# A change to a kernel

A Trainium2 kernel in Tile for eight cores. Each change is traced through the code before it is run; then its result is given, and at the end why.

## The inputs

From the reference program:

~~~python
kernel_name = 'mk_adaln_d1_jaxref_r8_e8062f'
~~~

The reference program's inputs, by name, type and shape, before any split over the cores:

~~~text
L0_attn_src: bfloat16 [4, 1024, 128]
L0_attn_ln1_g: bfloat16 [128]
L0_attn_ln1_b: bfloat16 [128]
L0_attn_ln2_g: bfloat16 [128]
L0_attn_ln2_b: bfloat16 [128]
L0_attn_W1: bfloat16 [128, 512]
L0_attn_b1: bfloat16 [512]
L0_attn_W2: bfloat16 [512, 128]
L0_attn_b2: bfloat16 [128]
L0_ffn_gate_w: bfloat16 [8, 128]
L0_ffn_w1: bfloat16 [8, 512, 128]
L0_ffn_b1: bfloat16 [8, 512]
L0_ffn_w2: bfloat16 [8, 128, 512]
L0_ffn_b2: bfloat16 [8, 128]
L0_ffn_sw1: bfloat16 [512, 128]
L0_ffn_sb1: bfloat16 [512]
L0_ffn_sw2: bfloat16 [128, 512]
L0_ffn_sb2: bfloat16 [128]
L0_c: bfloat16 [4, 128]
L0_wmod: bfloat16 [128, 768]
~~~

## The kernel

This version passes the check below.

~~~python
import numpy as np
import ml_dtypes
from concourse import bass, mybir
from concourse.libnrt import (
    PhysicalAddress,
    get_dma_mask_from_physical,
    logical_to_physical_core_id,
)
BF = mybir.dt.bfloat16
F32 = mybir.dt.float32
I32 = mybir.dt.int32
ACT = mybir.ActivationFunctionType
OP = mybir.AluOpType
AX = mybir.AxisListType
ET = mybir.EngineType
def input_shard_spec():
    return {
        "L0_attn_src": (("core_a", "core_b"), None, None),
        "L0_c": (("core_a", "core_b"), None),
    }
def _consts():
    ident = np.eye(128, dtype=np.float32)
    a = np.arange(128)[:, None]
    b = np.arange(64)[None, :]
    band = ((b <= a) & (a <= b + 64)).astype(np.float32)
    perm = np.zeros((2, 128, 128), np.float32)
    nsum = np.zeros((2, 128, 128), np.float32)
    for t in range(2):
        for gg in range(2):
            for r in range(32):
                perm[t, 32 * (2 * t + gg) + r, 64 * gg + r] = 1.0
            for i in range(4):
                head = 4 * (2 * t + gg) + i
                nsum[t, 8 * head : 8 * head + 8, 64 * gg + 32 + i] = -1.0
    mean = np.eye(128, dtype=np.float32)
    mean[127, :] = -1.0
    mean[:, 127] = 0.0
    wide = np.concatenate([ident, band, -1.0e30 * (1.0 - band), perm[0], perm[1], nsum[0], nsum[1], mean], axis=1)
    r = np.arange(128)
    cols = np.zeros((128, 12), np.float32)
    for gg in range(2):
        for i in range(4):
            q = r - 64 * gg
            cols[:, 4 * gg + i] = ((q >= 8 * i) & (q < 8 * i + 8)) | (q == 32 + i)
    q = r % 64
    cols[:, 8] = q < 32
    cols[:, 9] = (q >= 32) & (q < 36)
    cols[:, 10] = r < 127
    cols[:, 11] = r == 127
    par = np.zeros((2, 128, 10), np.float32)
    for h in range(2):
        t = 64 * np.arange(8)[None, :] + np.arange(128)[:, None]
        ok = (t >= 32) & (t < 544)
        if h == 1:
            ok |= t < 32
        else:
            ok |= t >= 544
        par[h, :, :8] = ok
        par[h, :, 8] = h
        par[h, :, 9] = 1 - h
    wide = np.concatenate([wide.astype(ml_dtypes.bfloat16), cols.view(ml_dtypes.bfloat16)], axis=1)
    return wide, par.reshape(256, 10)
def kernel(tc, ins, outs):
    nc = tc.nc
    V, S, G, T, Y = nc.vector, nc.scalar, nc.gpsimd, nc.tensor, nc.sync
    out = outs[0]
    wide_np, par_np = _consts()
    wide_d = nc.inline_tensor(wide_np, name="k_wide")
    par_d = nc.inline_tensor(par_np, name="k_par")
    x = ins["L0_attn_src"].rearrange("b s d -> (b s) d")
    pid = V.partition_id()
    hb = pid % 2
    with (
        tc.sbuf_pool(name="sb", bufs=1) as sb,
        tc.psum_pool(name="ps", bufs=1) as ps,
    ):
        BUFS = {"big": 2, "hd": 2, "o": 1, "y": 1, "tp0": 1, "tp1": 1}
        def bank(shape, tag, dt=F32):
            return ps.tile(shape, dt, name="ps_" + tag, tag=tag, bufs=BUFS[tag])
        def tp_tile(h, shape):
            return bank(shape, "tp%d" % h, BF)
        xm = sb.tile([128, 4, 128], BF, name="xm")
        xa = sb.tile([128, 8, 128], BF, name="xa")
        xh = sb.tile([64, 128], BF, name="xh")
        par2 = sb.tile([128, 2, 10], F32, name="par2")
        par = sb.tile([128, 10], F32, name="par")
        wide = sb.tile([128, 920], BF, name="wide")
        kc = sb.tile([128, 10], F32, name="kc")
        onec = sb.tile([128, 1], BF, name="onec")
        SEL = sb.tile([128, 2, 2, 128], BF, name="SEL")
        ccol = sb.tile([128, 1], BF, name="ccol")
        wmod = sb.tile([128, 768], BF, name="wmod")
        rst = sb.tile([14, 128], BF, name="rst")
        bflat = sb.tile([1, 9, 512], BF, name="bflat")
        e127 = sb.tile([1, 128], BF, name="e127")
        b2a = sb.tile([9, 128], BF, name="b2a")
        b2r = sb.tile([1, 128], BF, name="b2r")
        g2b = sb.tile([128, 2, 128], BF, name="g2b")
        W1 = sb.tile([128, 512], BF, name="W1")
        W2 = sb.tile([128, 4, 128], BF, name="W2")
        w1T = sb.tile([128, 9, 512], BF, name="w1T")
        w2T = sb.tile([128, 4, 9, 128], BF, name="w2T")
        every = sb.tile([128, 7, 2, 2, 128], BF, name="every")
        G.memset(kc[:, 0:1], float(np.exp(-1.0)))
        G.memset(kc[:, 1:2], 1e-5)
        G.memset(kc[:, 2:4], -0.5)
        for k, v in enumerate((1.0, 0.0, 1.0, 0.0, 1.44, 0.09)):
            G.memset(kc[:, 4 + k : 5 + k], v)
        G.memset(onec[:], 1.0)
        G.memset(e127[:], 0.0)
        G.memset(e127[:, 127:128], 1.0)
        G.memset(SEL[:], 0.0)
        S.preload_act_table_set("natural_log_exp_and_others")
        def row(name):
            return ins[name].rearrange("(a d) -> a d", a=1)
        Y.dma_start(out=xa[:], in_=x.rearrange("(i p) d -> p i d", p=128))
        Y.dma_start(out=xh[:], in_=x[480:544, :])
        Y.dma_start(out=par2[:], in_=par_d.rearrange("(h p) n -> p h n", h=2))
        S.dma_start(out=ccol[:], in_=ins["L0_c"].rearrange("a (p o) -> p (a o)", o=1))
        S.dma_start(out=wmod[:], in_=ins["L0_wmod"][:, :])
        S.dma_start(out=wide[:], in_=wide_d[:, :])
        def load_w1(lo, hi):
            src = ins["L0_ffn_sw1"][:, :] if lo == 8 else ins["L0_ffn_w1"][lo:hi].rearrange("e f d -> (e f) d")
            Y.dma_start_transpose(out=w1T[:, lo:hi, :].rearrange("p e f -> p (e f)").unsqueeze(1), in_=src)
        def load_w2(lo, hi):
            src = ins["L0_ffn_sw2"][:, :] if lo == 8 else ins["L0_ffn_w2"][lo:hi].rearrange("e d f -> (e d) f")
            Y.dma_start_transpose(out=w2T[:, :, lo:hi, :].rearrange("p c e d -> p c (e d)"), in_=src)
        load_w1(8, 9)
        Y.dma_start(out=bflat[:, 8, :], in_=row("L0_ffn_sb1"))
        Y.dma_start(out=bflat[:, 0:8, :], in_=ins["L0_ffn_b1"].rearrange("(a e) f -> a e f", a=1))
        load_w1(0, 2)
        load_w2(8, 9)
        Y.dma_start(out=g2b[:, 0, :], in_=ins["L0_attn_ln2_g"][:].partition_broadcast(128))
        Y.dma_start(out=g2b[:, 1, :], in_=ins["L0_attn_ln2_b"][:].partition_broadcast(128))
        Y.dma_start(out=b2a[0:8, :], in_=ins["L0_ffn_b2"][:, :])
        Y.dma_start(out=b2a[8:9, :], in_=row("L0_ffn_sb2"))
        Y.dma_start(out=b2r[:], in_=row("L0_attn_b2"))
        Y.dma_start(out=rst[0:1, :], in_=row("L0_attn_ln1_g"))
        Y.dma_start(out=rst[1:2, :], in_=row("L0_attn_ln1_b"))
        Y.dma_start(out=rst[2:10, :], in_=ins["L0_ffn_gate_w"][:, :])
        Y.dma_start(out=rst[10:14, :], in_=ins["L0_attn_b1"].rearrange("(c p) -> c p", p=128))
        Y.dma_start(out=W1[:], in_=ins["L0_attn_W1"][:, :])
        Y.dma_start(out=W2[:], in_=ins["L0_attn_W2"].rearrange("(c p) d -> p c d", p=128))
        load_w2(0, 2)
        load_w1(2, 8)
        load_w2(2, 8)
        cols = wide[:, 896:920].bitcast(F32)
        mean = wide[:, 768:896]
        ident = wide[:, 0:128]
        band = wide[:, 128:192]
        negb = wide[:, 192:256]
        perm = [wide[:, 256:384], wide[:, 384:512]]
        nsum = [wide[:, 512:640], wide[:, 640:768]]
        def rstd(out_, var):
            S.activation(out=out_, in_=var, func=ACT.Ln, bias=kc[0 : out_.shape[0], 1:2])
            S.activation(out=out_, in_=out_, func=ACT.Exp, scale=-0.5)
        def stats(mv, src, name):
            p = src.shape[0]
            st = sb.tile([128, 6], F32, name=name)
            V.bn_stats(out=st[0:p, :], in_=src)
            V.bn_aggr(out=mv, in_=st[0:p, :])
        th = sb.tile([128, 1], F32, name="th")
        sil = sb.tile([128, 3], BF, name="sil")
        mv1 = sb.tile([128, 5, 2], F32, name="mv1")
        rs1 = sb.tile([128, 5], F32, name="rs1")
        nm1 = sb.tile([128, 5], F32, name="nm1")
        st1 = sb.tile([128, 5, 6], F32, name="st1")
        xn = sb.tile([128, 4, 128], BF, name="xn")
        xnh = sb.tile([64, 128], BF, name="xnh")
        cs = sb.tile([128, 4], F32, name="cs")
        halo = sb.tile([128, 2, 2], F32, name="halo")
        lim = sb.tile([128, 2], F32, name="lim")
        okb = sb.tile([128, 2], BF, name="okb")
        oki = sb.tile([1, 1], I32, name="oki")
        hT = [sb.tile([128, 320], BF, name="hT%d" % h) for h in range(2)]
        sq = [sb.tile([128, 256], BF, name="sq%d" % h) for h in range(2)]
        rows = sb.tile([128, 2, 128], F32, name="rows")
        arow = sb.tile([128, 2, 128], F32, name="arow")
        G.tensor_tensor(out=th[:], in0=kc[:, 0:1], in1=ccol[:], op=OP.pow)
        with tc.manual_schedule(engines={ET.DVE, ET.Activation, ET.PE}):
            V.memset(mv1[:, 4, :], 1.0)
            V.tensor_copy(out=xm[:], in_=xa[:, bass.ds(hb * 4, 4), :])
            V.bn_stats(out=st1[:, 0, :], in_=xm[:, 0, :])
            V.bn_stats(out=st1[:, 1, :], in_=xm[:, 1, :])
            V.tensor_scalar(out=th[:], in0=th[:], scalar1=1.0, scalar2=None, op0=OP.add)
            V.bn_stats(out=st1[0:64, 4, :], in_=xh[:])
            V.reciprocal(out=th[:], in_=th[:])
            V.bn_stats(out=st1[:, 2, :], in_=xm[:, 2, :])
            V.tensor_tensor(out=sil[:, 0:1], in0=ccol[:], in1=th[:], op=OP.mult)
            V.tensor_tensor(out=th[:], in0=ccol[:], in1=th[:], op=OP.mult)
            V.bn_stats(out=st1[:, 3, :], in_=xm[:, 3, :])
            V.tensor_tensor(out=th[:], in0=th[:], in1=sil[:, 0:1], op=OP.subtract)
            V.bn_aggr(out=mv1[:, 0, :], in_=st1[:, 0, :])
            V.bn_aggr(out=mv1[:, 1, :], in_=st1[:, 1, :])
            V.tensor_copy(out=sil[:, 1:2], in_=th[:])
            V.bn_aggr(out=mv1[0:64, 4, :], in_=st1[0:64, 4, :])
            V.bn_aggr(out=mv1[:, 2, :], in_=st1[:, 2, :])
            V.tensor_tensor(out=sil[:, 2:3], in0=th[:], in1=sil[:, 1:2], op=OP.subtract)
            V.bn_aggr(out=mv1[:, 3, :], in_=st1[:, 3, :])
            rstd(rs1[:], mv1[:, :, 1])
            modp = bank([128, 4], "o")
            for k, src in enumerate((1, 0, 4, 3)):
                for q in range(3):
                    T.matmul(modp[:, k : k + 1], lhsT=wmod[:, 128 * src : 128 * src + 128], rhs=sil[:, q : q + 1], start=(q == 0), stop=(q == 2))
            V.tensor_copy(out=par[:], in_=par2[:, bass.ds(hb, 1), :].rearrange("p a n -> p (a n)"))
            V.scalar_tensor_tensor(out=nm1[:], in0=mv1[:, :, 0], scalar=-1.0, in1=rs1[:], op0=OP.mult, op1=OP.mult)
            V.tensor_scalar(out=xn[:, 0, :], in0=xm[:, 0, :], scalar1=mv1[:, 0, 0:1], scalar2=rs1[:, 0:1], op0=OP.subtract, op1=OP.mult)
            V.tensor_scalar(out=xn[:, 1, :], in0=xm[:, 1, :], scalar1=mv1[:, 1, 0:1], scalar2=rs1[:, 1:2], op0=OP.subtract, op1=OP.mult)
            for i in (2, 3):
                S.activation(out=xn[:, i, :], in_=xm[:, i, :], func=ACT.Identity, scale=rs1[:, i : i + 1], bias=nm1[:, i : i + 1])
            V.tensor_tensor(out=cs[:], in0=modp[:], in1=kc[:, 4:8], op=OP.add)
            V.tensor_scalar(out=xnh[:], in0=xh[:], scalar1=mv1[0:64, 4, 0:1], scalar2=rs1[0:64, 4:5], op0=OP.subtract, op1=OP.mult)
            V.tensor_tensor(out=lim[:], in0=cs[:, 0:2], in1=cs[:, 0:2], op=OP.mult)
            V.tensor_tensor(out=okb[:], in0=lim[:], in1=kc[:, 8:10], op=OP.is_le)
            Mx = sb.tile([128, 128], BF, name="Mx")
            G.tensor_scalar(out=Mx[:], in0=mean, scalar1=cs[:, 2:3], scalar2=None, op0=OP.mult)
            G.tensor_copy(out=Mx[:, 127:128], in_=cs[:, 3:4])
            for s_ in range(2):
                V.tensor_scalar(out=halo[:, s_, :], in0=cs[:, 0:2], scalar1=par[:, 8 + s_ : 9 + s_], scalar2=None, op0=OP.mult)
            okp = bank([1, 1], "y")
            tp = tp_tile(0, [128, 576])
            tph = tp[:, 512:576]
            for i in range(2):
                T.transpose(tp[:, 128 * i : 128 * i + 128], xn[:, i, :], ident)
            T.transpose(tph, xnh[:], wide[0:64, 0:64])
            T.transpose(tp[:, 256:384], xn[:, 2, :], ident)
            T.matmul(okp[:], lhsT=okb[:, 0:1], rhs=onec[:], start=True, stop=False)
            T.matmul(okp[:], lhsT=okb[:, 1:2], rhs=onec[:], start=False, stop=True)
            T.transpose(tp[:, 384:512], xn[:, 3, :], ident)
            tphs = tph[:, bass.ds(32 - hb * 32, 32)]
            V.tensor_copy(out=oki[:], in_=okp[:])
            V.tensor_scalar(out=hT[0][:, 32:320], in0=tp[:, 0:288], scalar1=cs[:, 0:1], scalar2=cs[:, 1:2], op0=OP.mult, op1=OP.add)
            V.tensor_scalar(out=hT[0][:, 0:32], in0=tphs, scalar1=halo[:, 0, 0:1], scalar2=halo[:, 0, 1:2], op0=OP.mult, op1=OP.add)
            V.tensor_tensor(out=sq[0][:], in0=hT[0][:, 32:288], in1=hT[0][:, 32:288], op=OP.mult)
            S.activation(out=sq[1][:], in_=tp[:, 256:512], func=ACT.Square, scale=cs[:, 0:1], bias=cs[:, 1:2])
            S.activation(out=hT[1][:, 0:288], in_=tp[:, 224:512], func=ACT.Identity, scale=cs[:, 0:1], bias=cs[:, 1:2])
            ops0 = [bank([128, 320], "big") for _ in range(2)]
            for t in range(2):
                T.matmul(ops0[t][:], lhsT=perm[t], rhs=hT[0][:], start=True, stop=False)
        def fold(e, tag, eng):
            wp = bank([128, 512], tag)
            T.matmul(wp[:], lhsT=Mx[:], rhs=w1T[:, e, :], start=True, stop=False)
            T.matmul(wp[:], lhsT=e127[:], rhs=bflat[:, e, :], start=False, stop=True)
            if eng is None:
                return wp
            eng(out=w1T[:, e, :], in_=wp[:])
        okr = nc.values_load(oki[0:1, 0:1], engines=[ET.PE, ET.DVE, ET.Pool], min_val=0, max_val=256)
        with tc.If(okr < 256):
            hm = sb.tile([128, 16], F32, name="hm")
            V.tensor_reduce(out=hm[:], in_=ident.rearrange("p (h d) -> p h d", d=8), axis=AX.X, op=OP.add)
            neg = sb.tile([128, 192], F32, name="neg")
            G.memset(neg[:], 0.0)
            G.affine_select(out=neg[:], in_=neg[:], pattern=[[1, 192]], compare_op=OP.is_ge, fill=-3.0e38, base=0, channel_multiplier=-1)
            G.affine_select(out=neg[:], in_=neg[:], pattern=[[-1, 192]], compare_op=OP.is_ge, fill=-3.0e38, base=64, channel_multiplier=1)
            for h in range(2):
                for i in range(2):
                    mx = sb.tile([128, 16], F32, name="mx", tag="mx", bufs=2)
                    for hd in range(16):
                        hq = sb.tile([128, 128], BF, name="hq", tag="hq", bufs=2)
                        V.tensor_scalar(out=hq[:], in0=hT[h][:, 32 + 128 * i : 160 + 128 * i], scalar1=hm[:, hd : hd + 1], scalar2=None, op0=OP.mult)
                        sc = bank([128, 192], "hd")
                        T.matmul(sc[:], lhsT=hq[:], rhs=hT[h][:, 128 * i : 128 * i + 192], start=True, stop=True)
                        sm = sb.tile([128, 192], F32, name="sm", tag="sm", bufs=2)
                        V.tensor_tensor(out=sm[:], in0=sc[:], in1=neg[:], op=OP.add)
                        V.tensor_reduce(out=mx[:, hd : hd + 1], in_=sm[:], axis=AX.X, op=OP.max)
                    mf = sb.tile([128, 16, 8], BF, name="mf", tag="mf", bufs=2)
                    V.memset(mf[:], 0.0)
                    V.tensor_copy(out=mf[:, :, 0], in_=mx[:])
                    mt = tp_tile(1, [128, 128])
                    T.transpose(mt[:], mf[:].rearrange("p h d -> p (h d)"), ident)
                    V.tensor_copy(out=sq[h][:, 128 * i : 128 * i + 128], in_=mt[:])
        mv2 = [sb.tile([128, 2, 2], F32, name="mv2%d" % h) for h in range(2)]
        KA = [sb.tile([128, 2, 320], BF, name="KA%d" % h) for h in range(2)]
        QR = [sb.tile([128, 2, 256], BF, name="QR%d" % h) for h in range(2)]
        QX = [sb.tile([128, 2, 8, 256], BF, name="QX%d" % h) for h in range(2)]
        VW = [sb.tile([128, 4, 16, 9], BF, name="VW%d" % h) for h in range(2)]
        def keys(h, t, src):
            S.activation(out=KA[h][:, t, :], in_=src[:], func=ACT.Identity, scale=cols[:, 8:9], bias=cols[:, 9:10])
        def expand(h, i):
            if h == 0 and i == 7:
                S.activation(out=QX[h][:, :, i, :], in_=QR[h][:], func=ACT.Identity, scale=cols[:, i : i + 1])
            else:
                V.tensor_scalar(out=QX[h][:, :, i, :], in0=QR[h][:], scalar1=cols[:, i : i + 1], scalar2=None, op0=OP.mult)
        def values_t(h):
            tpv = tp_tile(1 - h, [128, 4, 128])
            for j in range(4):
                T.transpose(tpv[:, j, :], hT[h][:, 64 * j : 64 * j + 128], ident)
            return tpv
        def values(h, tpv):
            V.tensor_copy(out=VW[h][:, :, :, 0:8], in_=tpv[:].rearrange("p j (h d) -> p j h d", d=8))
            G.tensor_copy(out=VW[h][:, :, :, 8], in_=par[:, 4 * h : 4 * h + 4].unsqueeze(2).to_broadcast([128, 4, 16]))
        def score(h, u):
            j, t = divmod(u, 2)
            big = bank([128, 8, 64], "big")
            pe_mask = h == 0 or t == 0
            T.matmul(big[:], lhsT=KA[h][:, t, 64 * j : 64 * j + 128], rhs=QX[h][:, t, :, 64 * j : 64 * j + 64], start=True, stop=not pe_mask)
            P2 = sb.tile([128, 8, 64], BF, name="P2", tag="P2", bufs=6)
            if pe_mask:
                T.matmul(big[:], lhsT=ident, rhs=negb.unsqueeze(1).to_broadcast([128, 8, 64]), start=False, stop=True)
                S.activation(out=P2[:], in_=big[:], func=ACT.Exp)
            else:
                P = sb.tile([128, 8, 64], BF, name="P", tag="P", bufs=3)
                S.activation(out=P[:], in_=big[:], func=ACT.Exp)
                V.tensor_tensor(out=P2[:], in0=P[:], in1=band.unsqueeze(1).to_broadcast([128, 8, 64]), op=OP.mult)
            return P2
        def weigh(h, u, P2, oT):
            j, t = divmod(u, 2)
            for i in range(4):
                pr = 4 * t + i
                T.matmul(
                    oT[:, j % 2, pr, :],
                    lhsT=P2[:, 2 * i : 2 * i + 2, :].rearrange("p a q -> p (a q)"),
                    rhs=VW[h][:, j, 2 * pr : 2 * pr + 2, :].rearrange("p a d -> p (a d)"),
                    start=True, stop=True,
                )
        def normalise(h, ti, oT):
            rden = sb.tile([128, 2, 8, 2], F32, name="rden%d%d" % (h, ti))
            att = sb.tile([128, 2, 8, 2, 8], BF, name="att%d%d" % (h, ti))
            o5 = oT[:].rearrange("p w a (b d) -> p w a b d", d=9)
            V.reciprocal(out=rden[:], in_=o5[:, :, :, :, 8])
            for w in range(2):
                V.tensor_tensor(out=att[:, w], in0=o5[:, w, :, :, 0:8], in1=rden[:, w].unsqueeze(3).to_broadcast([128, 8, 2, 8]), op=OP.mult)
            return att
        def merge(h, ti, att, y1):
            T.matmul(y1[:, ti, :], lhsT=hT[h][:, 32 + 128 * ti : 160 + 128 * ti], rhs=ident, start=True, stop=False)
            for hp in range(2):
                dst = y1[:, ti, :].rearrange("p (a b d) -> p a b d", b=2, d=8)[:, :, hp, :]
                for w in range(2):
                    T.matmul(dst, lhsT=SEL[:, w, hp, :], rhs=att[:, w, :, hp, :], start=False, stop=(w == 1 and hp == 1))
            stats(mv2[h][:, ti, :], y1[:, ti, :], "st2%d%d" % (h, ti))
        def rstd2(out_, mv, name):
            if name.endswith("0"):
                return rstd(out_, mv[:, :, 1])
            ve = sb.tile([128, 2], F32, name=name)
            G.tensor_scalar(out=ve[:], in0=mv[:, :, 1], scalar1=1e-5, scalar2=None, op0=OP.add)
            G.tensor_tensor(out=out_, in0=ve[:], in1=kc[:, 2:4], op=OP.pow)
        acc = [sb.tile([128, 2, 128], F32, name="acc%d" % h) for h in range(2)]
        xT = [sb.tile([128, 256], BF, name="xT%d" % h) for h in range(2)]
        h4T = [sb.tile([128, 256], BF, name="h4T%d" % h) for h in range(2)]
        def chain(h, y1):
            rs2 = sb.tile([128, 2], F32, name="rs2%d" % h)
            rstd2(rs2[:], mv2[h], "ve2%d" % h)
            xn2 = sb.tile([128, 2, 128], BF, name="xn2%d" % h)
            tp2 = tp_tile(h, [128, 2, 128])
            for i in range(2):
                V.tensor_scalar(out=xn2[:, i, :], in0=y1[:, i, :], scalar1=mv2[h][:, i, 0:1], scalar2=rs2[:, i : i + 1], op0=OP.subtract, op1=OP.mult)
                T.transpose(tp2[:, i, :], xn2[:, i, :], ident)
            x1T = sb.tile([128, 256], BF, name="x1T%d" % h)
            V.tensor_scalar(out=x1T[:], in0=tp2[:].rearrange("p i n -> p (i n)"), scalar1=RT[:, 0:1], scalar2=RT[:, 1:2], op0=OP.mult, op1=OP.add)
            f1 = sb.tile([128, 4, 256], BF, name="f1%d" % h)
            for c2 in range(2):
                big = bank([128, 2, 256], "big" if h else "hd")
                for u in range(2):
                    c = 2 * c2 + u
                    T.matmul(big[:, u, :], lhsT=W1[:, 128 * c : 128 * c + 128], rhs=x1T[:], start=True, stop=True)
                    if u:
                        S.activation(out=f1[:, c, :], in_=big[:, u, :], func=ACT.Relu, bias=BT[:, c : c + 1])
                    else:
                        V.tensor_scalar(out=f1[:, c, :], in0=big[:, u, :], scalar1=BT[:, c : c + 1], scalar2=0.0, op0=OP.add, op1=OP.max)
            y2 = bank([128, 2, 128], "big" if h else "y")
            mv3 = sb.tile([128, 2, 2], F32, name="mv3%d" % h)
            rs3 = sb.tile([128, 2], F32, name="rs3%d" % h)
            for i in range(2):
                T.matmul(y2[:, i, :], lhsT=ones[:], rhs=b2r[:], start=True, stop=False)
                T.matmul(y2[:, i, :], lhsT=x1T[:, 128 * i : 128 * i + 128], rhs=ident, start=False, stop=False)
                for c in range(4):
                    T.matmul(y2[:, i, :], lhsT=f1[:, c, 128 * i : 128 * i + 128], rhs=W2[:, c, :], start=False, stop=(c == 3))
                stats(mv3[:, i, :], y2[:, i, :], "st3%d%d" % (h, i))
            rstd2(rs3[:], mv3, "ve3%d" % h)
            yn = sb.tile([128, 2, 128], F32, name="yn%d" % h)
            mv4 = sb.tile([128, 2, 2], F32, name="mv4%d" % h)
            rs4 = sb.tile([128, 2], F32, name="rs4%d" % h)
            for i in range(2):
                V.scalar_tensor_tensor(out=yn[:, i, :], in0=y2[:, i, :], scalar=mv3[:, i, 0:1], in1=Grow[:], op0=OP.subtract, op1=OP.mult)
            for i in range(2):
                V.scalar_tensor_tensor(out=acc[h][:, i, :], in0=yn[:, i, :], scalar=rs3[:, i : i + 1], in1=xB[:, 2 * h + i, :], op0=OP.mult, op1=OP.add)
                stats(mv4[:, i, :], acc[h][:, i, :], "st4%d%d" % (h, i))
            rstd2(rs4[:], mv4, "ve4%d" % h)
            if h == 0:
                dum = sb.tile([128, 2], F32, name="dum")
                S.activation(out=dum[:], in_=rs4[:], func=ACT.Gelu)
            xn4 = sb.tile([128, 2, 128], BF, name="xn4%d" % h)
            tp4 = tp_tile(h, [128, 2, 128])
            for i in range(2):
                V.tensor_scalar(out=xn4[:, i, :], in0=acc[h][:, i, :], scalar1=mv4[:, i, 0:1], scalar2=rs4[:, i : i + 1], op0=OP.subtract, op1=OP.mult)
                T.transpose(tp4[:, i, :], xn4[:, i, :], ident)
            V.tensor_scalar(out=xT[h][:], in0=tp4[:].rearrange("p i n -> p (i n)"), scalar1=cols[:, 10:11], scalar2=cols[:, 11:12], op0=OP.mult, op1=OP.add)
            V.tensor_scalar(out=h4T[h][:], in0=tp4[:].rearrange("p i n -> p (i n)"), scalar1=cs[:, 2:3], scalar2=cs[:, 3:4], op0=OP.mult, op1=OP.add)
        def gate(h):
            gp = bank([128, 2, 8], "tp%d" % h)
            for i in range(2):
                T.matmul(gp[:, i, :], lhsT=h4T[h][:, 128 * i : 128 * i + 128], rhs=gwT[:], start=True, stop=True)
            lg = sb.tile([128, 2, 8], F32, name="lg%d" % h)
            m8 = sb.tile([128, 2, 8], F32, name="m8%d" % h)
            ex = sb.tile([128, 2, 8], F32, name="ex%d" % h)
            en = sb.tile([128, 2, 8], F32, name="en%d" % h)
            den = sb.tile([128, 2], F32, name="den%d" % h)
            lr = sb.tile([128, 2, 8], F32, name="lr%d" % h)
            we = sb.tile([128, 2, 9], F32, name="we%d" % h)
            web = sb.tile([128, 2, 9], BF, name="web%d" % h)
            weT = sb.tile([9, 2, 128], BF, name="weT%d" % h)
            V.tensor_copy(out=lg[:], in_=gp[:])
            for i in range(2):
                V.max(out=m8[:, i, :], in_=lg[:, i, :])
            V.tensor_tensor(out=ex[:], in0=lg[:], in1=m8[:, :, 0:1].to_broadcast([128, 2, 8]), op=OP.subtract)
            S.activation(out=ex[:], in_=ex[:], func=ACT.Tanh, scale=0.5)
            V.tensor_scalar(out=en[:], in0=ex[:], scalar1=-1.0, scalar2=1.0, op0=OP.mult, op1=OP.add)
            V.reciprocal(out=en[:], in_=en[:])
            V.scalar_tensor_tensor(out=ex[:], in0=ex[:], scalar=1.0, in1=en[:], op0=OP.add, op1=OP.mult)
            V.tensor_reduce(out=den[:], in_=ex[:], axis=AX.X, op=OP.add)
            V.reciprocal(out=den[:], in_=den[:])
            V.tensor_tensor(out=ex[:], in0=ex[:], in1=den[:].unsqueeze(2).to_broadcast([128, 2, 8]), op=OP.mult)
            V.memset(m8[:, :, 2:8], 3.0e38)
            for i in range(2):
                V.match_replace(out=lr[:, i, :], in_to_replace=m8[:, i, :], in_values=lg[:, i, :], imm_value=-3.0e38)
            V.tensor_tensor(out=lr[:], in0=lr[:], in1=lg[:], op=OP.not_equal)
            V.memset(we[:, :, 8:9], 1.0)
            V.tensor_tensor(out=we[:, :, 0:8], in0=ex[:], in1=lr[:], op=OP.mult)
            V.tensor_copy(out=web[:], in_=we[:])
            tpw = tp_tile(h, [9, 2, 128])
            for i in range(2):
                T.transpose(tpw[:, i, :], web[:, i, :], ident)
            V.tensor_copy(out=weT[:], in_=tpw[:])
            return we, weT
        ycount = [0]
        hcount = [0]
        def ytag():
            ycount[0] += 1
            return ("y", "o")[ycount[0] % 2]
        def htag(h):
            hcount[0] += h
            return ("hd", "big")[(hcount[0] // 2) % 2]
        def hidden(h, e, hid):
            for c2 in range(2):
                hd = bank([128, 2, 256], htag(h))
                for u in range(2):
                    c = 2 * c2 + u
                    T.matmul(hd[:, u, :], lhsT=w1T[:, e, 128 * c : 128 * c + 128], rhs=xT[h][:], start=True, stop=True)
                S.activation(out=hid[:, 2 * c2 : 2 * c2 + 2, :], in_=hd[:], func=ACT.Gelu)
        def project(h, e, hid, we, weT):
            yp = bank([128, 2, 128], ytag())
            for i in range(2):
                for c in range(4):
                    T.matmul(yp[:, i, :], lhsT=hid[:, c, 128 * i : 128 * i + 128], rhs=w2T[:, c, e, :], start=(c == 0), stop=(c == 3 and e != 8))
                if e == 8:
                    T.matmul(yp[:, i, :], lhsT=weT[:, i, :], rhs=b2a[:], start=False, stop=True)
            if e == 8:
                V.tensor_tensor(out=acc[h][:], in0=yp[:], in1=acc[h][:], op=OP.add)
            else:
                for i in range(2):
                    V.scalar_tensor_tensor(out=acc[h][:, i, :], in0=yp[:, i, :], scalar=we[:, i, e : e + 1], in1=acc[h][:, i, :], op0=OP.mult, op1=OP.add)
        def y1_tile():
            return bank([128, 2, 128], "hd")
        with tc.manual_schedule(engines={ET.DVE, ET.Activation, ET.PE}):
            for t in range(2):
                T.matmul(ops0[t][:, 32:288], lhsT=nsum[t], rhs=sq[0][:], start=False, stop=True)
            for t in range(2):
                S.copy(out=QR[0][:, t, :], in_=ops0[t][:, 32:288])
            tpvA = values_t(0)
            rowp = bank([128, 2, 128], "y")
            for k, src in enumerate((2, 5)):
                for q in range(3):
                    T.matmul(rowp[:, k, :], lhsT=sil[:, q : q + 1].to_broadcast([128, 128]), rhs=wmod[:, 128 * src : 128 * src + 128], start=(q == 0), stop=(q == 2))
            for t in range(2):
                keys(0, t, ops0[t])
            for i in range(8):
                expand(0, i)
            S.copy(out=rows[:], in_=rowp[:])
            S.activation(out=arow[:], in_=rowp[:], func=ACT.Abs)
            g1 = sb.tile([128, 2, 128], F32, name="g1")
            gbr = sb.tile([128, 128], BF, name="gbr")
            G.tensor_scalar(out=arow[:], in0=arow[:], scalar1=0.25, scalar2=None, op0=OP.max)
            G.tensor_scalar(out=g1[:], in0=rows[:], scalar1=0.0, scalar2=2.0, op0=OP.is_ge, op1=OP.mult)
            G.tensor_scalar(out=g1[:], in0=g1[:], scalar1=-1.0, scalar2=None, op0=OP.add)
            G.tensor_tensor(out=g1[:], in0=g1[:], in1=arow[:], op=OP.mult)
            G.tensor_copy(out=gbr[:], in_=g1[:, 1, :])
            for w in range(2):
                for hp in range(2):
                    G.tensor_copy(out=SEL[64 * hp : 64 * hp + 64, w, hp, 64 * w : 64 * w + 64], in_=wide[64 * hp : 64 * hp + 64, 64 * hp : 64 * hp + 64])
            Grow = sb.tile([128, 128], BF, name="Grow")
            Brow = sb.tile([128, 128], F32, name="Brow")
            G.tensor_tensor(out=Grow[:], in0=g1[:, 0, :], in1=g2b[:, 0, :], op=OP.mult)
            G.tensor_tensor(out=Brow[:], in0=g1[:, 0, :], in1=g2b[:, 1, :], op=OP.mult)
            xB = sb.tile([128, 4, 128], F32, name="xB")
            G.tensor_tensor(out=xB[:], in0=xm[:], in1=Brow[:].unsqueeze(1).to_broadcast([128, 4, 128]), op=OP.add)
            G.tensor_tensor(out=b2a[:], in0=b2a[:], in1=g1[0:9, 1, :], op=OP.mult)
            ones = sb.tile([1, 128], BF, name="ones")
            G.memset(ones[:], 1.0)
            order = [0, 8, 1, 2, 3, 4, 5, 6, 7]
            for e in (8, 0, 1, 2, 3, 4, 5, 6, 7):
                G.tensor_tensor(out=w2T[:, :, e, :], in0=w2T[:, :, e, :], in1=gbr[:].unsqueeze(1).to_broadcast([128, 4, 128]), op=OP.mult)
            values(0, tpvA)
            w8 = fold(8, "hd", None)
            w0 = fold(0, "hd", None)
            p = {}
            p[0] = score(0, 0)
            V.tensor_copy(out=w1T[:, 8, :], in_=w8[:])
            V.tensor_copy(out=w1T[:, 0, :], in_=w0[:])
            V.tensor_scalar(out=hT[1][:, 288:320], in0=tphs, scalar1=halo[:, 1, 0:1], scalar2=halo[:, 1, 1:2], op0=OP.mult, op1=OP.add)
            p[1] = score(0, 1)
            ops1 = []
            for t in range(2):
                ops1.append(bank([128, 320], "hd"))
                T.matmul(ops1[t][:], lhsT=perm[t], rhs=hT[1][:], start=True, stop=False)
                T.matmul(ops1[t][:, 32:288], lhsT=nsum[t], rhs=sq[1][:], start=False, stop=True)
                V.tensor_copy(out=QR[1][:, t, :], in_=ops1[t][:, 32:288])
            p[2] = score(0, 2)
            oT0 = bank([128, 2, 8, 18], "o")
            weigh(0, 0, p[0], oT0)
            keys(1, 0, ops1[0])
            p[3] = score(0, 3)
            weigh(0, 1, p[1], oT0)
            for i in range(4):
                expand(1, i)
            p[4] = score(0, 4)
            weigh(0, 2, p[2], oT0)
            tpvB = values_t(1)
            keys(1, 1, ops1[1])
            p[5] = score(0, 5)
            weigh(0, 3, p[3], oT0)
            att0 = normalise(0, 0, oT0)
            p[6] = score(0, 6)
            oT1 = bank([128, 2, 8, 18], "y")
            weigh(0, 4, p[4], oT1)
            for i in range(4, 8):
                expand(1, i)
            p[7] = score(0, 7)
            weigh(0, 5, p[5], oT1)
            y1A = y1_tile()
            merge(0, 0, att0, y1A)
            weigh(0, 6, p[6], oT1)
            weigh(0, 7, p[7], oT1)
            att1 = normalise(0, 1, oT1)
            merge(0, 1, att1, y1A)
            values(1, tpvB)
            tpb = tp_tile(1, [128, 14])
            T.transpose(tpb[:], rst[:], wide[0:14, 0:14])
            RT = sb.tile([128, 2], F32, name="RT")
            BT = sb.tile([128, 4], F32, name="BT")
            gwT = sb.tile([128, 8], BF, name="gwT")
            V.tensor_copy(out=RT[:], in_=tpb[:, 0:2])
            V.tensor_copy(out=gwT[:], in_=tpb[:, 2:10])
            V.tensor_copy(out=BT[:], in_=tpb[:, 10:14])
        for e in (1, 2):
            fold(e, "tp1", V.tensor_copy)
        chain(0, y1A)
        y1B = y1_tile()
        for ti in range(2):
            oT = bank([128, 2, 8, 18], "o")
            for u in range(4 * ti, 4 * ti + 4):
                weigh(1, u, score(1, u), oT)
            merge(1, ti, normalise(1, ti, oT), y1B)
        gA = gate(0)
        for e in (3, 4, 5, 6, 7):
            fold(e, "tp0", V.tensor_copy)
        chain(1, y1B)
        gB = gate(1)
        fin = [sb.tile([128, 2, 128], BF, name="fin%d" % h) for h in range(2)]
        work = [(h, e) for h in range(2) for e in order]
        prev = None
        for h, e in work + [(None, None)]:
            if h is not None:
                hid = sb.tile([128, 4, 256], BF, name="hid", tag="hid", bufs=3)
                hidden(h, e, hid)
            if prev is not None:
                ph, pe, phid = prev
                project(ph, pe, phid, *(gA, gB)[ph])
                if pe == order[-1]:
                    V.tensor_copy(out=fin[ph][:], in_=acc[ph][:])
            prev = (h, e, hid) if h is not None else None
        def dest(r, h):
            return out.rearrange("b (r h i p) d -> p (b r) h i d", r=2, h=2, p=128)[:, r, h, :, :]
        G.tensor_copy(out=every[0:1, 0, 0, 0, 0:2], in_=h4T[0][0:1, 0:2])
        with tc.collective(replica_groups=[list(range(8))], shared_outs=[every[:]], sems=2) as cc:
            for arm in tc.SwitchCoreId([ET.Pool, ET.SP], n=256):
                rank = arm.logical % 8
                par_ = arm.node_id_4 & 1
                base = arm.logical - rank
                phys = [logical_to_physical_core_id(base + r, par_, trn_type="TRN2") for r in range(8)]
                masks = [get_dma_mask_from_physical(phys[r], phys[0]) for r in range(8)]
                root = PhysicalAddress.from_phys(phys[0], node_id=arm.node_id_4)
                if rank == 0:
                    cc.wait_entry_barrier(synchronizes=[every[:]])
                for h in range(2):
                    if rank:
                        cc.remote_dma(
                            every[:, rank - 1, h, :, :], fin[h][:], remote_sem=cc.sems[h],
                            pid=root.pnc, routing_id=root.rid, dma_engine_mask=masks[rank],
                        )
                    else:
                        inc = sum(bin(m).count("1") for m in masks[1:])
                        cc.wait_inc(cc.sems[h], inc, acquire=[every[:]])
                        Y.dma_start(out=dest(0, h), in_=fin[h][:])
                        for r in range(1, 8):
                            Y.dma_start(out=dest(r, h), in_=every[:, r - 1, h, :, :])
~~~

## The check

Each version is built for the chip and then run in the instruction-level simulator with its race detector on. The run must end, and the outputs must be finite and agree with the reference within bounds. A version can fail by a data race, a semaphore race, a deadlock, NaN or inf, wrong values, a read of memory that it has not written, or a refusal by the build. The simulator fills memory that was never written with NaN and refuses most reads of bytes that still belong to an earlier tile. Tile gives a tile its slot at its first write; tiles of one tag take their slots in the order in which the code first writes them, while other ready work may be reordered; a deadlock over slots is found when the kernel is built. The race detector takes semaphore waits and drains, with what follows from them, as order. Queue order serves between TensorE's matmuls and transposes, except in the row-tile case below; on another engine it does not order a compute instruction's write after an earlier compute instruction's read, whatever the distance. It also counts as data races, when nothing orders them, two engines on one PSUM bank and 32-partition quadrant, reads included; two matmuls from different row tiles of one tiling mode into one bank and quadrant; and two Pool instructions in which different Q7 cores both read or both write the same 16 partitions, the cores being counted from each operand's start partition. A wait on an engine's compute instruction covers its earlier compute instructions. Most reads of SBUF or PSUM bytes last written under another tensor's name are refused, padding included.

## Change 1, to the kernel above

~~~diff
--- before.py
+++ after.py
@@ -92,6 +92,8 @@
         wmod = sb.tile([128, 768], BF, name="wmod")
         rst = sb.tile([14, 128], BF, name="rst")
         bflat = sb.tile([1, 9, 512], BF, name="bflat")
+        bz = sb.tile([128, 2, 512], BF, name="bz")
+        zero = sb.tile([128, 512], BF, name="zero")
         e127 = sb.tile([1, 128], BF, name="e127")
         b2a = sb.tile([9, 128], BF, name="b2a")
         b2r = sb.tile([1, 128], BF, name="b2r")
@@ -107,6 +109,7 @@
         for k, v in enumerate((1.0, 0.0, 1.0, 0.0, 1.44, 0.09)):
             G.memset(kc[:, 4 + k : 5 + k], v)
         G.memset(onec[:], 1.0)
+        G.memset(zero[:], 0.0)
         G.memset(e127[:], 0.0)
         G.memset(e127[:, 127:128], 1.0)
         G.memset(SEL[:], 0.0)
@@ -126,10 +129,9 @@
             src = ins["L0_ffn_sw2"][:, :] if lo == 8 else ins["L0_ffn_w2"][lo:hi].rearrange("e d f -> (e d) f")
             Y.dma_start_transpose(out=w2T[:, :, lo:hi, :].rearrange("p c e d -> p c (e d)"), in_=src)
         load_w1(8, 9)
-        Y.dma_start(out=bflat[:, 8, :], in_=row("L0_ffn_sb1"))
-        Y.dma_start(out=bflat[:, 0:8, :], in_=ins["L0_ffn_b1"].rearrange("(a e) f -> a e f", a=1))
         load_w1(0, 2)
         load_w2(8, 9)
+        Y.dma_start(out=bflat[:, 1:8, :], in_=ins["L0_ffn_b1"][1:8, :].rearrange("(a e) f -> a e f", a=1))
         Y.dma_start(out=g2b[:, 0, :], in_=ins["L0_attn_ln2_g"][:].partition_broadcast(128))
         Y.dma_start(out=g2b[:, 1, :], in_=ins["L0_attn_ln2_b"][:].partition_broadcast(128))
         Y.dma_start(out=b2a[0:8, :], in_=ins["L0_ffn_b2"][:, :])
@@ -177,6 +179,13 @@
         rows = sb.tile([128, 2, 128], F32, name="rows")
         arow = sb.tile([128, 2, 128], F32, name="arow")
         G.tensor_tensor(out=th[:], in0=kc[:, 0:1], in1=ccol[:], op=OP.pow)
+        def warm(n, w=512):
+            wp = bank([128, 512], "hd")
+            for _ in range(n):
+                T.matmul(wp[:, 0:w], lhsT=zero[:, 0:128], rhs=zero[:, 0:w], start=True, stop=True)
+        V.memset(bz[:], 0.0)
+        Y.dma_start(out=bz[127:128, 0, :], in_=row("L0_ffn_sb1"))
+        Y.dma_start(out=bz[127:128, 1, :], in_=ins["L0_ffn_b1"][0:1, :])
         with tc.manual_schedule(engines={ET.DVE, ET.Activation, ET.PE}):
             V.memset(mv1[:, 4, :], 1.0)
             V.tensor_copy(out=xm[:], in_=xa[:, bass.ds(hb * 4, 4), :])
@@ -227,6 +236,7 @@
             T.matmul(okp[:], lhsT=okb[:, 0:1], rhs=onec[:], start=True, stop=False)
             T.matmul(okp[:], lhsT=okb[:, 1:2], rhs=onec[:], start=False, stop=True)
             T.transpose(tp[:, 384:512], xn[:, 3, :], ident)
+            warm(2)
             tphs = tph[:, bass.ds(32 - hb * 32, 32)]
             V.tensor_copy(out=oki[:], in_=okp[:])
             V.tensor_scalar(out=hT[0][:, 32:320], in0=tp[:, 0:288], scalar1=cs[:, 0:1], scalar2=cs[:, 1:2], op0=OP.mult, op1=OP.add)
@@ -237,10 +247,12 @@
             ops0 = [bank([128, 320], "big") for _ in range(2)]
             for t in range(2):
                 T.matmul(ops0[t][:], lhsT=perm[t], rhs=hT[0][:], start=True, stop=False)
+            warm(1, 256)
         def fold(e, tag, eng):
             wp = bank([128, 512], tag)
-            T.matmul(wp[:], lhsT=Mx[:], rhs=w1T[:, e, :], start=True, stop=False)
-            T.matmul(wp[:], lhsT=e127[:], rhs=bflat[:, e, :], start=False, stop=True)
+            T.matmul(wp[:], lhsT=Mx[:], rhs=w1T[:, e, :], start=True, stop=eng is None)
+            if eng:
+                T.matmul(wp[:], lhsT=e127[:], rhs=bflat[:, e, :], start=False, stop=True)
             if eng is None:
                 return wp
             eng(out=w1T[:, e, :], in_=wp[:])
@@ -291,7 +303,7 @@
             G.tensor_copy(out=VW[h][:, :, :, 8], in_=par[:, 4 * h : 4 * h + 4].unsqueeze(2).to_broadcast([128, 4, 16]))
         def score(h, u):
             j, t = divmod(u, 2)
-            big = bank([128, 8, 64], "big")
+            big = bank([128, 8, 64], "hd" if u % 3 == 2 else "big")
             pe_mask = h == 0 or t == 0
             T.matmul(big[:], lhsT=KA[h][:, t, 64 * j : 64 * j + 128], rhs=QX[h][:, t, :, 64 * j : 64 * j + 64], start=True, stop=not pe_mask)
             P2 = sb.tile([128, 8, 64], BF, name="P2", tag="P2", bufs=6)
@@ -349,7 +361,7 @@
             V.tensor_scalar(out=x1T[:], in0=tp2[:].rearrange("p i n -> p (i n)"), scalar1=RT[:, 0:1], scalar2=RT[:, 1:2], op0=OP.mult, op1=OP.add)
             f1 = sb.tile([128, 4, 256], BF, name="f1%d" % h)
             for c2 in range(2):
-                big = bank([128, 2, 256], "big" if h else "hd")
+                big = bank([128, 2, 256], "big" if h else ("y", "tp1")[c2])
                 for u in range(2):
                     c = 2 * c2 + u
                     T.matmul(big[:, u, :], lhsT=W1[:, 128 * c : 128 * c + 128], rhs=x1T[:], start=True, stop=True)
@@ -494,8 +506,8 @@
             w0 = fold(0, "hd", None)
             p = {}
             p[0] = score(0, 0)
-            V.tensor_copy(out=w1T[:, 8, :], in_=w8[:])
-            V.tensor_copy(out=w1T[:, 0, :], in_=w0[:])
+            V.tensor_tensor(out=w1T[:, 8, :], in0=w8[:], in1=bz[:, 0, :], op=OP.add)
+            V.tensor_tensor(out=w1T[:, 0, :], in0=w0[:], in1=bz[:, 1, :], op=OP.add)
             V.tensor_scalar(out=hT[1][:, 288:320], in0=tphs, scalar1=halo[:, 1, 0:1], scalar2=halo[:, 1, 1:2], op0=OP.mult, op1=OP.add)
             p[1] = score(0, 1)
             ops1 = []
@@ -541,8 +553,6 @@
             V.tensor_copy(out=RT[:], in_=tpb[:, 0:2])
             V.tensor_copy(out=gwT[:], in_=tpb[:, 2:10])
             V.tensor_copy(out=BT[:], in_=tpb[:, 10:14])
-        for e in (1, 2):
-            fold(e, "tp1", V.tensor_copy)
         chain(0, y1A)
         y1B = y1_tile()
         for ti in range(2):
@@ -550,9 +560,9 @@
             for u in range(4 * ti, 4 * ti + 4):
                 weigh(1, u, score(1, u), oT)
             merge(1, ti, normalise(1, ti, oT), y1B)
+        for e in range(1, 8):
+            fold(e, "hd", S.copy if e % 2 else V.tensor_copy)
         gA = gate(0)
-        for e in (3, 4, 5, 6, 7):
-            fold(e, "tp0", V.tensor_copy)
         chain(1, y1B)
         gB = gate(1)
         fin = [sb.tile([128, 2, 128], BF, name="fin%d" % h) for h in range(2)]
~~~

### Trace

1. The hunks, in the diff's order.
 - New SBUF tiles `bz` [128,2,512] BF (2 KiB per partition) and `zero` [128,512] BF (1 KiB).
 - `G.memset(zero[:], 0.0)`.
 - The loads of `bflat` rows 8 and 0 go; rows 1 to 7 are loaded after `load_w2(8, 9)`.
 - `warm` is defined (tag "hd"); `bz` is zeroed, and its partition 127 is loaded by two DMAs.
 - `warm(2)` and `warm(1, 256)` are called on PE.
 - `fold` drops its bias matmul when `eng is None`.
 - `score` takes its bank from "hd" when `u % 3 == 2`, else from "big".
 - `chain(0)` takes its two hidden banks from "y" and "tp1".
 - The evacuations of `w8` and `w0` add `bz`.
 - The folds of 1..7 move to after the scores of half 1, in "hd", split between ACT and DVE.

2. Is `zero` legal and written before it is read? It has one writer, the Pool memset over all 128×512 elements. `warm` reads `zero[:, 0:128]` and `zero[:, 0:w]` with w 512 or 256, and writes at most 512 fp32, one bank. The dependency is in named tiles, so Tile places the wait. Nothing reads the warm banks, so they are free once the matmuls finish. Closed.

3. Are all bytes of `bz` written? `V.memset(bz[:], 0.0)` covers them. The DMAs to `bz[127:128, 0, :]` and `bz[127:128, 1, :]` follow in the code and overlap the memset, so Tile orders them as write after write. The sources are 512 bf16 elements, like the row they replace. `w8[:]` is the only PSUM operand in `V.tensor_tensor(out=w1T[:, 8, :], in0=w8[:], in1=bz[:, 0, :], op=OP.add)`; the Trainium skill's PSUM page allows VectorE one tensor input from PSUM. Both inputs start at partition 0. Values: `e127` put the bias on output row 127 alone, and `bz` is nonzero only there. Closed.

4. Does anything still read `bflat` rows 0 or 8? `fold` reads `bflat[:, e, :]` only under `if eng:`. Calls with `eng` use `range(1, 8)`; calls with None use 8 and 0. With None, `stop=eng is None` ends the group after one matmul. Rows 1 to 7 are loaded. Closed.

5. Space: `bz` and `zero` add 3 KiB per partition. The large tiles (`w1T` 9, `w2T` 9, `bflat` 9, `every` 7, two `QX` of 8 each, P2 6, hid 6 KiB) come to about 62 KiB, and the rest are mostly 2 KiB or less, far under 208 KiB. PSUM remains 2+2+1+1+1+1 = 8 banks. Closed.

6. The "hd" slots before the scores. First writes run: warm(2), warm(1), the `sc` tiles in the `If` when built, then `w8`, `w0`. The warm tiles have no readers and `sc` tiles are read at once by DVE. `w8` and `w0` take the two slots; between them and their evacuation stands `p[0] = score(0, 0)`, with 0 % 3 = 0, in "big". It needs no "hd" slot, so DVE reaches the two adds and frees both. `p[1]` is also in "big".

7. The next "hd" tiles are `ops1.append(bank([128, 320], "hd"))` for t = 0 and 1. They take the slots of `w8` and `w0`, so both of two "hd" slots are held. Who reads `ops1[0]`? `V.tensor_copy(out=QR[1][:, t, :], in_=ops1[t][:, 32:288])` on DVE, and `keys(1, 0, ops1[0])`, which is an `S.activation`. `ops1[1]` is read likewise by `keys(1, 1, ops1[1])`. A slot comes back only after all accessors of its tile.

8. Next in the code stands `p[2] = score(0, 2)`. With u = 2, 2 % 3 = 2, so the new tag is "hd". Its first write is `T.matmul(big[:], lhsT=KA[h][:, t, ...` and needs a third "hd" slot. Can either holder be freed first?
 - `ops1[0]` needs `keys(1, 0, ops1[0])`, two lines later, after `weigh(0, 0, p[0], oT0)`.
 - `ops1[1]` needs `keys(1, 1, ops1[1])`, after `p[4]` and `tpvB`.
 Both are on ACT.

9. Could ACT run `keys(1, 0, ...)` ahead? The whole passage is inside `with tc.manual_schedule(engines={ET.DVE, ET.Activation, ET.PE})`, whose name and engine list say that PE, ACT and DVE keep the written order there. Within `score(0, 2)` the mask branch holds, since h == 0, and issues `S.activation(out=P2[:], in_=big[:], func=ACT.Exp)`. That Exp precedes `keys(1, 0, ...)` on ACT, and the Trainium skill's PSUM page calls the ScalarE queue strict FIFO. The Exp waits for the matmul of u = 2; the matmul waits for a slot; the slot waits for `keys(1, 0, ...)`; that waits behind the Exp. The ring is closed.

10. Was it open before? With "big", score(0, 2) followed score(0, 0) and score(0, 1) in two slots; the slot of u = 0 is freed by its own Exp, earlier on ACT. So `keys(1, 0, ...)` was reached. The change of tag alone makes the ring. It depends on no data and no timing: the `If` tiles are done by then, and `warm` holds nothing.

11. Remaining places. `score(0, 5)` comes after `keys(1, 1, ops1[1])`, so only the u = 2 tile could hold the other slot; sound. `y1A` follows, and by then the u = 2 tile has been read by its Exp. In `chain(0)`, "y" follows `oT1`, read by `normalise(0, 1, oT1)`, and `y2` follows the c2 = 0 bank after its two f1 reads; "tp1" follows `tpb`, read by RT, gwT and BT copies. No ring there.

12. Half 1: the "hd" first writes run y1A, score(1, 2), y1B (at `merge(1, 0)`), score(1, 5), then the folds. `y1A` is freed in `chain(0)`; `y1B` holds one slot until `chain(1)`, and the folds cycle through the other, each freed by its `eng` copy. The folded weights for 1..7 are written before `hidden` reads them in the code. No fault.

13. Ranking: one fault, certain on any order that keeps the written ACT order, which the block asks for. Tile allocates slots at build time, so the build should find that no slot can be given to score(0, 2). The forecast is a deadlock over "hd" between `ops1[0]`, score(0, 2) and `keys(1, 0, ops1[0])`. The only doubt is whether the builder could move `keys` ahead of the Exp.

Verdict before the run: it deadlocks (chance of passing: 5 in 100).

### Result

The version deadlocked.

~~~text
concourse.bass_interp.DeadlockException: Deadlock detected!
Tile ps_hd_865 (needed by I-866, InstMatmult from kernel.py::308) is waiting for a slot of tag 'hd' of pool 'ps' (bufs=2); all of that tag's slots are held by ps_hd_857, ps_hd_861.
If the tiles on a line above must be live at the same time, raise bufs= for their tag or give some of them another tag.
Core 0, ins I-868, InstMatmult from kernel.py::311 deadlocked waiting for instruction I-866, InstMatmult from kernel.py::308 to start in instruction I-868
Core 0, ins I-869, InstActivation from kernel.py::312 deadlocked waiting for instruction I-868, InstMatmult from kernel.py::311 to complete in instruction I-869
Core 0, ins I-871, InstMatmult from kernel.py::322 deadlocked waiting for instruction I-868, InstMatmult from kernel.py::311 to start in instruction I-871
Core 0, ins I-872, InstMatmult from kernel.py::322 deadlocked waiting for instruction I-871, InstMatmult from kernel.py::322 to start in instruction I-872
Core 0, ins I-873, InstMatmult from kernel.py::322 deadlocked waiting for instruction I-872, InstMatmult from kernel.py::322 to start in instruction I-873
Core 0, ins I-875, InstActivation from kernel.py::290 deadlocked waiting for instruction I-869, InstActivation from concourse/kernel
~~~

## Trying a fix

Steps 7 to 9 found this. ps_hd_865 is the bank of score(0, 2), first written by I-866; the holders ps_hd_857 and ps_hd_861 are ops1[0] and ops1[1]. I-869 is its Exp, ahead of keys at line 290. Only score(0, 2) needs another tag.

~~~diff
--- before.py
+++ after.py
@@ -304,5 +304,5 @@
         def score(h, u):
             j, t = divmod(u, 2)
-            big = bank([128, 8, 64], "hd" if u % 3 == 2 else "big")
+            big = bank([128, 8, 64], "hd" if u % 3 == 2 and (h or u > 2) else "big")
             pe_mask = h == 0 or t == 0
             T.matmul(big[:], lhsT=KA[h][:, t, 64 * j : 64 * j + 128], rhs=QX[h][:, t, :, 64 * j : 64 * j + 64], start=True, stop=not pe_mask)
~~~

score(0, 2) now takes the "big" slot that the Exp of u = 0 frees, so ACT reaches keys(1, 0). score(0, 5) and y1A come after both keys, and half 1 keeps its "hd" scores while chain(0), which needs no "hd" slot, frees y1A. No bank is added. What remains is a fault that the deadlock hid, such as in the moved folds or the bz loads; none shows in the code. Chance of passing: 88 in 100.

The patched version passed the check.

The pass confirms that giving `score(0, 2)` a "big" slot removes the deadlock; the patched version was not run on a chip. The patch cures the fault. It gives up the third bank for `score(0, 2)`, which again waits for the Exp of u = 0, and keeps "hd" for `score(0, 5)` and for u = 2 and 5 of half 1. The moved folds, the `warm` calls and the `bz` adds passed only together, so none is proven alone.

## Why change 1 failed

The deciding rule is that a tile gets its slot at its first write and waits while all slots of its tag are held. It comes from the check's text and the message.

The passing kernel has the same `ops1` tiles under "hd". What protected these lines there was the tag of `score(0, 2)`: it took "big", whose slots the earlier Exps release.

On a chip. The build stops while the instructions are being ordered, so no program exists and nothing reaches a chip.

The trace in hindsight. The forecast was right, and steps 7 to 9 decided it.

One count is false. Step 8 says `keys(1, 0, ops1[0])` stands "two lines later" than `p[2] = score(0, 2)`; it is three lines later, after the `oT0` line and `weigh(0, 0, p[0], oT0)`. The ring is unaffected.

Step 9 took the written ACT order partly from the name `manual_schedule`, and step 13 left open that `keys` might move ahead of the Exp. The message settles this: activation I-875 waits for I-869.

The patched version keeps the other changes, which supports steps 2 to 6 and 12 and what step 11 says of "y" and "tp1". Its u = 2 tile of half 0 is in "big", so the run does not test what step 11 says of that tile in "hd".

To carry over. When a tile is moved to another tag, list the tiles holding that tag's slots at its first write. Then check that for at least one of them every remaining access can run without waiting for the new tile.
